# A change to a kernel

A Trainium2 kernel in Tile. Each change is traced through the code before it is run; then its result is given, and at the end why.

## The inputs

The reference program's inputs, by name, type and shape:

~~~text
x: float32 [32, 128, 56, 56]
L0_conv_dw_weight: float32 [4, 128, 128]
L0_conv_dw_bias: float32 [4, 128]
L0_conv_fc1_w: float32 [33, 128]
L0_conv_fc1_b: float32 [33]
L0_conv_fc2_w: float32 [4, 33]
L0_conv_fc2_b: float32 [4]
L0_conv_ds_weight: float32 [128, 1, 3, 3]
L0_conv_ds_bias: float32 [128]
L1_conv_coeffs: float32 [10]
L2_conv_Wq: float32 [512, 64]
L2_conv_bq: float32 [512]
L2_conv_Wk: float32 [512, 64]
L2_conv_bk: float32 [512]
L2_conv_Wv: float32 [128, 128]
L2_conv_bv: float32 [128]
L2_conv_Wp: float32 [128, 1, 3, 3]
L2_conv_bp: float32 [128]
L3_conv_norm_w: float32 [128]
L3_conv_norm_b: float32 [128]
L3_conv_in_proj_w: float32 [512, 128]
L3_conv_conv_w: float32 [256, 4]
L3_conv_conv_b: float32 [256]
L3_conv_x_proj_w: float32 [40, 256]
L3_conv_dt_proj_w: float32 [256, 8]
L3_conv_dt_proj_b: float32 [256]
L3_conv_A_log: float32 [256, 16]
L3_conv_D: float32 [256]
L3_conv_out_proj_w: float32 [128, 256]
~~~

## The kernel

This version passes the check below.

~~~python
from contextlib import ExitStack
import numpy as np
import concourse.bass as bass
import concourse.tile as tile
from concourse import mybir
from concourse.bass import ds
from concourse.masks import make_identity
from concourse._compat import with_exitstack
F32 = mybir.dt.float32
AF = mybir.ActivationFunctionType
ALU = mybir.AluOpType
AX = mybir.AxisListType
P = 128
H = W = 56
L = H * W
ROWS = 8
CH = ROWS * W
NCH = L // CH
HALO = 5
PW = W + 2 * HALO
UNROLL = 2
KEXP = 4
HID = 33
TEMP = 34.0
DILATIONS = (1, 3, 5)
NSPL = 10
NKNOT = 14
GMIN, GMAX = -2.0, 2.0
SCH = 2 * W * 7
HEADS = 8
GRID = 8
P2 = GRID * GRID
D2 = L // HEADS
ATT_EPS = 1e-7
DI = 2
NST = 16
DTR = 8
DCONV = 4
GN_EPS = 1e-5
LN_EPS = 1e-5
@with_exitstack
def tile_conv_stack(ctx: ExitStack, tc: tile.TileContext, out: bass.AP, x: bass.AP, w: dict):
    nc = tc.nc
    B = x.shape[0]
    const = ctx.enter_context(tc.tile_pool(name="const", bufs=1))
    xpool = ctx.enter_context(tc.tile_pool(name="xpool", bufs=2))
    big = ctx.enter_context(tc.tile_pool(name="big", bufs=2))
    small = ctx.enter_context(tc.tile_pool(name="small", bufs=2))
    tmp = ctx.enter_context(tc.tile_pool(name="tmp", bufs=2))
    spl = ctx.enter_context(tc.tile_pool(name="spl", bufs=2))
    attp = ctx.enter_context(tc.tile_pool(name="attp", bufs=1))
    ssm = ctx.enter_context(tc.tile_pool(name="ssm", bufs=2))
    ps_mm = ctx.enter_context(tc.tile_pool(name="ps_mm", bufs=4, space=bass.MemoryType.PSUM))
    ps_bc = ctx.enter_context(tc.tile_pool(name="ps_bc", bufs=2, space=bass.MemoryType.PSUM))
    ps_y = ctx.enter_context(tc.tile_pool(name="ps_y", bufs=1, space=bass.MemoryType.PSUM))
    def load(name, shape, src=None):
        t = const.tile(list(shape), F32, tag=name, name=name)
        nc.sync.dma_start(t[:], w[name] if src is None else src)
        return t
    gmat = load("gmat", [P, P])
    dwT = load("dwT", [P, KEXP, P])
    dwb = load("dwb", [P, KEXP])
    fc1T = load("fc1T", [P, HID])
    fc1b = load("fc1b", [HID, 1])
    fc2T = load("fc2T", [HID, KEXP])
    fc2b = load("fc2b", [P, KEXP], w["fc2b"].to_broadcast([P, KEXP]))
    dsw = load("dsw", [P, 9])
    dsb = load("dsb", [P, 1])
    wqT = load("wqT", [P2 + 1, HEADS * P2])
    wkT = load("wkT", [P2 + 1, HEADS * P2])
    wv = load("wv", [P, P])
    wp = load("wp", [P, 9])
    bp = load("bp", [P, 1])
    normw = load("normw", [P, 1])
    normb = load("normb", [P, 1])
    inT = load("inT", [P, 2 * DI * P])
    convb = load("convb", [P, DI])
    xprojT = load("xprojT", [P, DI, P])
    dtT = load("dtT", [P, DI * P])
    dtb = load("dtb", [P, DI])
    amat = load("alog", [P, DI, NST])
    dvec = load("dvec", [P, DI])
    outT = load("outT", [P, DI, P])
    ident = const.tile([P, P], F32, name="ident")
    make_identity(nc, ident[:])
    jmat = const.tile([P, P], F32, name="jmat")
    nc.vector.memset(jmat[:], 1.0 / P)
    cent = const.tile([P, P], F32, name="cent")
    nc.vector.tensor_sub(cent[:], ident[:], jmat[:])
    mhalf = const.tile([P, 1], F32, name="mhalf")
    nc.vector.memset(mhalf[:], -0.5)
    one = const.tile([P, 1], F32, name="one")
    nc.vector.memset(one[:], 1.0)
    dsdiag = const.tile([P, 9, P], F32, name="dsdiag")
    wpdiag = const.tile([P, 9, P], F32, name="wpdiag")
    for t in range(9):
        nc.vector.tensor_scalar_mul(dsdiag[:, t, :], ident[:], dsw[:, t : t + 1])
        nc.vector.tensor_scalar_mul(wpdiag[:, t, :], ident[:], wp[:, t : t + 1])
    ddiag = const.tile([P, DI, P], F32, name="ddiag")
    for db in range(DI):
        nc.vector.tensor_scalar_mul(ddiag[:, db, :], ident[:], dvec[:, db : db + 1])
    dsbh = const.tile([P, 1], F32, name="dsbh")
    nc.vector.tensor_scalar_mul(dsbh[:], dsb[:], 0.5)
    convbh = const.tile([P, DI], F32, name="convbh")
    nc.vector.tensor_scalar_mul(convbh[:], convb[:], 0.5)
    NM = NKNOT - 2
    cpad = const.tile([P, NSPL + 4], F32, name="cpad")
    nc.vector.memset(cpad[:], 0.0)
    nc.sync.dma_start(cpad[:, 2 : 2 + NSPL], w["coeffs"].to_broadcast([P, NSPL]))
    pc = const.tile([P, NM], F32, name="pc")
    nc.vector.tensor_add(pc[:], cpad[:, 0:NM], cpad[:, 2 : 2 + NM])
    nc.vector.scalar_tensor_tensor(pc[:], cpad[:, 1 : 1 + NM], -2.0, pc[:], ALU.mult, ALU.add)
    nc.vector.tensor_scalar_mul(pc[:], pc[:], 1.0 / 6.0)
    qc = cpad[:, 1 : 1 + NM]
    clast = cpad[:, 1 + NSPL : 2 + NSPL]
    negm = const.tile([P, NM], F32, name="negm")
    for m in range(NM):
        nc.vector.memset(negm[:, m : m + 1], -float(m + 1))
    bv1 = const.tile([P, 2], F32, name="bv1")
    nc.vector.memset(bv1[:], 1.0)
    nc.sync.dma_start(bv1[:, 0:1], w["bv"])
    winT = const.tile([P, DCONV, DI * P], F32, name="winT")
    nc.sync.dma_start(winT[:], w["convwT"].to_broadcast([P, DCONV * DI * P]).rearrange("p (k e) -> p k e", k=DCONV))
    for k in range(DCONV):
        nc.vector.tensor_mul(winT[:, k, :], winT[:, k, :], inT[:, 0 : DI * P])
    wzT = inT[:, DI * P :]
    nc.scalar.activation(amat[:], amat[:], AF.Exp)
    nc.vector.tensor_scalar_mul(amat[:], amat[:], -1.0)
    pad = const.tile([P, PW, PW], F32, name="pad")
    nc.vector.memset(pad[:], 0.0)
    def psum(cols=CH, rows=P):
        t = ps_mm.tile([P, 512], F32, tag="mm", name="mm")
        return t[:rows, :cols]
    def group_stats(xt):
        st = small.tile([P, NCH, 6], F32, tag="st", name="st")
        for j in range(NCH):
            nc.vector.bn_stats(st[:, j, :], xt[:, j * CH : (j + 1) * CH])
        mv = small.tile([P, 2], F32, tag="mv", name="mv")
        nc.vector.bn_aggr(mv[:], st[:].rearrange("p a b -> p (a b)"))
        pm = psum(1)
        nc.tensor.matmul(pm, gmat[:], mv[:, 0:1], start=True, stop=True)
        mg = small.tile([P, 1], F32, tag="mg", name="mg")
        nc.vector.tensor_copy(mg[:], pm)
        dm = small.tile([P, 1], F32, tag="dm", name="dm")
        nc.vector.tensor_sub(dm[:], mv[:, 0:1], mg[:])
        vv = small.tile([P, 1], F32, tag="vv", name="vv")
        nc.vector.scalar_tensor_tensor(vv[:], dm[:], dm[:, 0:1], mv[:, 1:2], ALU.mult, ALU.add)
        pv = psum(1)
        nc.tensor.matmul(pv, gmat[:], vv[:], start=True, stop=True)
        ve = small.tile([P, 1], F32, tag="ve", name="ve")
        nc.vector.tensor_scalar_add(ve[:], pv, GN_EPS)
        rs = small.tile([P, 1], F32, tag="rs", name="rs")
        nc.gpsimd.tensor_tensor(rs[:], ve[:], mhalf[:], ALU.pow)
        return mg, rs, dm
    def normalize(dst, src, mg, rs):
        nc.vector.tensor_scalar(dst, src, mg[:, 0:1], rs[:, 0:1], ALU.subtract, ALU.mult)
    def silu(dst, ps, bias_half):
        v = tmp.tile([P, CH], F32, tag="v", name="v")
        t = tmp.tile([P, CH], F32, tag="t", name="t")
        nc.scalar.activation(v[:], ps, AF.Identity, bias=bias_half, scale=0.5)
        nc.scalar.activation(t[:], ps, AF.Tanh, bias=bias_half, scale=0.5)
        nc.vector.scalar_tensor_tensor(dst, t[:], 1.0, v[:], ALU.add, ALU.mult)
    def depthwise(j, dil, diag):
        ps = psum()
        for t in range(9):
            r0 = HALO + j * ROWS + (t // 3 - 1) * dil
            c0 = HALO + (t % 3 - 1) * dil
            nc.tensor.matmul(
                ps.rearrange("p (r c) -> p r c", c=W),
                diag[:, t, :],
                pad[:, r0 : r0 + ROWS, c0 : c0 + W],
                start=(t == 0),
                stop=(t == 8),
            )
        return ps
    def dynamic_conv(xt):
        mg, rs, dm = group_stats(xt)
        pooled = small.tile([P, 1], F32, tag="pooled", name="pooled")
        nc.vector.tensor_mul(pooled[:], dm[:], rs[:])
        ph = psum(1, HID)
        nc.tensor.matmul(ph, fc1T[:], pooled[:], start=True, stop=True)
        hid = small.tile([HID, 1], F32, tag="hid", name="hid")
        nc.vector.tensor_scalar(hid[:], ph, fc1b[:, 0:1], 0.0, ALU.add, ALU.max)
        pl = psum(KEXP)
        nc.tensor.matmul(pl, hid[:].to_broadcast([HID, P]), fc2T[:], start=True, stop=True)
        att = small.tile([P, KEXP], F32, tag="att", name="att")
        nc.vector.tensor_add(att[:], pl, fc2b[:])
        mx = small.tile([P, 1], F32, tag="mx", name="mx")
        nc.vector.tensor_reduce(mx[:], att[:], AX.X, ALU.max)
        nc.vector.tensor_scalar(att[:], att[:], mx[:, 0:1], 1.0 / TEMP, ALU.subtract, ALU.mult)
        nc.scalar.activation(att[:], att[:], AF.Exp)
        nc.vector.tensor_reduce(mx[:], att[:], AX.X, ALU.add)
        nc.vector.reciprocal(mx[:], mx[:])
        nc.vector.tensor_scalar_mul(att[:], att[:], mx[:, 0:1])
        aggT = small.tile([P, P], F32, tag="aggT", name="aggT")
        nc.vector.tensor_scalar_mul(aggT[:], dwT[:, 0, :], att[:, 0:1])
        for k in range(1, KEXP):
            nc.vector.scalar_tensor_tensor(aggT[:], dwT[:, k, :], att[:, k : k + 1], aggT[:], ALU.mult, ALU.add)
        prod = small.tile([P, KEXP], F32, tag="attb", name="attb")
        nc.vector.tensor_mul(prod[:], att[:], dwb[:])
        aggb = small.tile([P, 1], F32, tag="aggb", name="aggb")
        nc.vector.tensor_reduce(aggb[:], prod[:], AX.X, ALU.add)
        for j in range(NCH):
            xn = tmp.tile([P, CH], F32, tag="xn", name="xn")
            normalize(xn[:], xt[:, j * CH : (j + 1) * CH], mg, rs)
            ps = psum()
            nc.tensor.matmul(ps, aggT[:], xn[:], start=True, stop=True)
            r0 = HALO + j * ROWS
            nc.scalar.activation(
                pad[:, r0 : r0 + ROWS, HALO : HALO + W],
                ps.rearrange("p (r c) -> p r c", c=W),
                AF.Identity,
                bias=aggb[:, 0:1],
            )
        for j in range(NCH):
            cols = slice(j * CH, (j + 1) * CH)
            for dil in DILATIONS:
                ps = depthwise(j, dil, dsdiag)
                g = tmp.tile([P, CH], F32, tag="g", name="g")
                silu(g[:], ps, dsbh[:, 0:1])
                nc.gpsimd.tensor_add(xt[:, cols], xt[:, cols], g[:])
    def spline(xt):
        mg, rs, _ = group_stats(xt)
        for j in range(L // SCH):
            xs = xt[:, j * SCH : (j + 1) * SCH]
            u = spl.tile([P, SCH], F32, tag="u", name="u")
            normalize(u[:], xs, mg, rs)
            nc.vector.tensor_scalar(u[:], u[:], GMIN, GMAX, ALU.max, ALU.min)
            wgt = spl.tile([P, SCH], F32, tag="wgt", name="wgt")
            nc.vector.tensor_scalar(wgt[:], u[:], GMAX, clast, ALU.is_ge, ALU.mult)
            nc.gpsimd.tensor_add(xs, xs, wgt[:])
            nc.vector.tensor_scalar(u[:], u[:], -GMIN, (NKNOT - 1) / (GMAX - GMIN), ALU.add, ALU.mult)
            for m in range(NM):
                hat = spl.tile([P, SCH], F32, tag="hat", name="hat")
                nc.scalar.activation(hat[:], u[:], AF.Abs, bias=negm[:, m : m + 1])
                nc.scalar.activation(hat[:], hat[:], AF.Relu, bias=one[:, 0:1], scale=-1.0)
                wgt = spl.tile([P, SCH], F32, tag="wgt", name="wgt")
                nc.scalar.activation(wgt[:], hat[:], AF.Square)
                nc.vector.tensor_scalar(wgt[:], wgt[:], pc[:, m : m + 1], qc[:, m : m + 1], ALU.mult, ALU.add)
                nc.vector.tensor_mul(wgt[:], wgt[:], hat[:])
                nc.gpsimd.tensor_add(xs, xs, wgt[:])
    def linear_attention(xt):
        mg, rs, _ = group_stats(xt)
        xn = big.tile([P, L + DCONV - 1], F32, tag="big", name="xn2")[:, :L]
        normalize(xn, xt[:], mg, rs)
        s1 = attp.tile([P, H * GRID], F32, tag="s1", name="s1")
        nc.vector.tensor_reduce(s1[:], xn.rearrange("p (a b) -> p a b", b=W // GRID), AX.X, ALU.add)
        s2 = attp.tile([P, GRID, GRID], F32, tag="s2", name="s2")
        nc.vector.tensor_reduce(
            s2[:], s1[:].rearrange("p (a r b) -> p a b r", a=GRID, b=GRID), AX.X, ALU.add
        )
        pt = psum(P, P2)
        nc.tensor.transpose(pt, s2[:].rearrange("p a b -> p (a b)"), ident[:])
        poolT = attp.tile([P2 + 1, P], F32, tag="poolT", name="poolT")
        nc.scalar.activation(poolT[:P2, :], pt, AF.Copy, scale=float(GRID * GRID) / L)
        nc.vector.memset(poolT[P2 : P2 + 1, :], 1.0)
        pk = psum(HEADS * P2)
        nc.tensor.matmul(pk, poolT[:], wkT[:], start=True, stop=True)
        k = attp.tile([P, HEADS * P2], F32, tag="k", name="k")
        nc.scalar.activation(k[:], pk, AF.Relu)
        qT = attp.tile([P2, HEADS, P], F32, tag="qT", name="qT")
        for g in range(2):
            pq = psum(4 * P, P2)
            for i in range(4):
                h = 4 * g + i
                nc.tensor.matmul(
                    pq[:, i * P : (i + 1) * P], wqT[:, h * P2 : (h + 1) * P2], poolT[:], start=True, stop=True
                )
            nc.scalar.activation(
                qT[:, 4 * g : 4 * g + 4, :].rearrange("p a b -> p (a b)"), pq, AF.Relu
            )
        pw = psum(HEADS * P2)
        nc.tensor.matmul(pw, wv[:], k[:], start=True, stop=True)
        wk = attp.tile([P, HEADS * P2], F32, tag="wk", name="wk")
        nc.vector.tensor_copy(wk[:], pw)
        pb = psum(2 * HEADS, P2)
        for h in range(HEADS):
            nc.tensor.matmul(
                pb[:, 2 * h : 2 * h + 2], k[:, h * P2 : (h + 1) * P2], bv1[:], start=True, stop=True
            )
        kb = attp.tile([P2, 2 * HEADS], F32, tag="kb", name="kb")
        nc.vector.tensor_copy(kb[:], pb)
        pd = psum(HEADS)
        for h in range(HEADS):
            nc.tensor.matmul(
                pd[:, h : h + 1], qT[:, h, :], kb[:, 2 * h + 1 : 2 * h + 2], start=True, stop=True
            )
        rden = attp.tile([P, HEADS], F32, tag="rden", name="rden")
        nc.vector.tensor_scalar_add(rden[:], pd, ATT_EPS)
        nc.vector.reciprocal(rden[:], rden[:])
        for h in range(HEADS):
            px = psum(D2, P2)
            nc.tensor.matmul(
                px, wk[:, h * P2 : (h + 1) * P2], xn[:, h * D2 : (h + 1) * D2], start=True, stop=True
            )
            kx = attp.tile([P2, D2], F32, tag="kx", name="kx", bufs=2)
            nc.scalar.activation(kx[:], px, AF.Identity, bias=kb[:, 2 * h : 2 * h + 1])
            pa = psum(D2)
            nc.tensor.matmul(pa, qT[:, h, :], kx[:], start=True, stop=True)
            r0 = HALO + h * (D2 // W)
            nc.vector.tensor_scalar_mul(
                pad[:, r0 : r0 + D2 // W, HALO : HALO + W],
                pa.rearrange("p (r c) -> p r c", c=W),
                rden[:, h : h + 1],
            )
        for j in range(NCH):
            cols = slice(j * CH, (j + 1) * CH)
            ps = depthwise(j, 1, wpdiag)
            nc.vector.scalar_tensor_tensor(xt[:, cols], ps, bp[:, 0:1], xt[:, cols], ALU.add, ALU.add)
    def mamba(xt, dst):
        mg, rs, _ = group_stats(xt)
        xn = big.tile([P, L + DCONV - 1], F32, tag="big", name="xn3")
        var = big.tile([P, L + DCONV - 1], F32, tag="big", name="var")[:, :L]
        nc.vector.memset(xn[:, : DCONV - 1], 0.0)
        xc0 = xn[:, DCONV - 1 :]
        for j in range(NCH):
            cols = slice(j * CH, (j + 1) * CH)
            xg = tmp.tile([P, CH], F32, tag="xn", name="xg")
            normalize(xg[:], xt[:, cols], mg, rs)
            pc_ = psum()
            nc.tensor.matmul(pc_, cent[:], xg[:], start=True, stop=True)
            sq = tmp.tile([P, CH], F32, tag="g", name="sq")
            nc.scalar.activation(sq[:], pc_, AF.Square)
            nc.vector.tensor_copy(xc0[:, cols], pc_)
            pv = psum()
            nc.tensor.matmul(pv, jmat[:], sq[:], start=True, stop=True)
            nc.vector.tensor_scalar_add(var[:, cols], pv, LN_EPS)
        nc.scalar.activation(var, var, AF.Ln)
        nc.scalar.activation(var, var, AF.Exp, scale=-0.5)
        nc.vector.tensor_mul(xc0, xc0, var)
        nc.vector.tensor_scalar(xc0, xc0, normw[:, 0:1], normb[:, 0:1], ALU.mult, ALU.add)
        last = small.tile([P, NST, DI], F32, tag="last", name="last")
        for j in range(NCH):
            cols = slice(j * CH, (j + 1) * CH)
            xc = ssm.tile([P, DI, CH], F32, tag="xc", name="xc")
            sz = ssm.tile([P, DI, CH], F32, tag="sz", name="sz")
            for db in range(DI):
                ch = slice(db * P, (db + 1) * P)
                ps = psum()
                for k in range(DCONV):
                    nc.tensor.matmul(
                        ps, winT[:, k, ch], xn[:, j * CH + k : j * CH + k + CH], start=(k == 0), stop=(k == DCONV - 1)
                    )
                silu(xc[:, db, :], ps, convbh[:, db : db + 1])
                ps = psum()
                nc.tensor.matmul(ps, wzT[:, ch], xc0[:, cols], start=True, stop=True)
                silu(sz[:, db, :], ps, 0.0)
            ps = psum()
            for db in range(DI):
                nc.tensor.matmul(ps, xprojT[:, db, :], xc[:, db, :], start=(db == 0), stop=(db == DI - 1))
            dbl = ssm.tile([P, CH], F32, tag="dbl", name="dbl")
            nc.scalar.copy(dbl[:], ps)
            delta = ssm.tile([P, DI, CH], F32, tag="delta", name="delta")
            du = ssm.tile([P, DI, CH], F32, tag="du", name="du")
            for db in range(DI):
                ps = psum()
                nc.tensor.matmul(ps, dtT[:, db * P : (db + 1) * P], dbl[:], start=True, stop=True)
                nc.scalar.activation(du[:, db, :], ps, AF.Abs, bias=dtb[:, db : db + 1])
                nc.vector.tensor_scalar(delta[:, db, :], ps, dtb[:, db : db + 1], 0.0, ALU.add, ALU.max)
            nc.scalar.activation(du[:], du[:], AF.Exp, scale=-1.0)
            nc.scalar.activation(du[:], du[:], AF.Ln, bias=one[:, 0:1])
            nc.vector.tensor_add(delta[:], delta[:], du[:])
            nc.vector.tensor_mul(du[:], delta[:], xc[:])
            py = [ps_y.tile([P, 512], F32, tag=f"y{db}", name=f"y{db}")[:, :CH] for db in range(DI)]
            for db in range(DI):
                nc.tensor.matmul(py[db], ddiag[:, db, :], xc[:, db, :], start=True, stop=False)
            for n in range(NST):
                pb = ps_bc.tile([P, 512], F32, tag="bc", name="pb")[:, :CH]
                nc.tensor.matmul(
                    pb, ident[:, DTR + n : DTR + n + 1].to_broadcast([P, P]), dbl[:], start=True, stop=True
                )
                pcn = ps_bc.tile([P, 512], F32, tag="bc", name="pcn")[:, :CH]
                nc.tensor.matmul(
                    pcn,
                    ident[:, DTR + NST + n : DTR + NST + n + 1].to_broadcast([P, P]),
                    dbl[:],
                    start=True,
                    stop=True,
                )
                cs = ssm.tile([P, CH], F32, tag="cs", name="cs")
                nc.scalar.copy(cs[:], pcn)
                da = ssm.tile([P, DI, CH], F32, tag="da", name="da")
                for db in range(DI):
                    nc.scalar.activation(da[:, db, :], delta[:, db, :], AF.Exp, scale=amat[:, db, n : n + 1])
                dbu = ssm.tile([P, DI, CH], F32, tag="dbu", name="dbu")
                nc.vector.tensor_mul(dbu[:], du[:], pb.unsqueeze(1).to_broadcast([P, DI, CH]))
                hs = ssm.tile([P, DI, CH], F32, tag="hs", name="hs")
                for db in range(DI):
                    nc.vector.tensor_tensor_scan(
                        hs[:, db, :],
                        da[:, db, :],
                        dbu[:, db, :],
                        0.0 if j == 0 else last[:, n, db : db + 1],
                        ALU.mult,
                        ALU.add,
                    )
                if j < NCH - 1:
                    nc.gpsimd.tensor_copy(last[:, n, :], hs[:, :, CH - 1])
                hc = ssm.tile([P, DI, CH], F32, tag="hc", name="hc")
                nc.gpsimd.tensor_mul(hc[:], hs[:], cs[:].unsqueeze(1).to_broadcast([P, DI, CH]))
                for db in range(DI):
                    nc.tensor.matmul(py[db], ident[:], hc[:, db, :], start=False, stop=(n == NST - 1))
            for db in range(DI):
                nc.vector.tensor_mul(sz[:, db, :], sz[:, db, :], py[db])
            ps = psum()
            for db in range(DI):
                nc.tensor.matmul(ps, outT[:, db, :], sz[:, db, :], start=(db == 0), stop=(db == DI - 1))
            nc.vector.tensor_add(xt[:, cols], xt[:, cols], ps)
            nc.sync.dma_start(dst[:, cols], xt[:, cols])
    xv = x.rearrange("b c l -> c b l")
    ov = out.rearrange("b c l -> c b l")
    unroll = UNROLL if B % UNROLL == 0 else 1
    with tc.For_i(0, B, unroll) as i:
        for b in range(unroll):
            xt = xpool.tile([P, L], F32, tag="x", name="x")
            nc.sync.dma_start(xt[:], xv[:, ds(i + b, 1), :].squeeze(1))
            dynamic_conv(xt)
            spline(xt)
            linear_attention(xt)
            mamba(xt, ov[:, ds(i + b, 1), :].squeeze(1))
def _layout(a):
    c = np.ascontiguousarray
    group = np.kron(np.eye(P // 4, dtype=np.float32), np.full((4, 4), 0.25, np.float32))
    def halves(v):
        return c(np.moveaxis(v.reshape((DI, P) + v.shape[1:]), 0, 1))
    def padded(v, rows, cols):
        return c(np.pad(v, ((0, rows - v.shape[0]), (0, cols - v.shape[1]))))
    def biased(v, b):
        return c(np.concatenate([v.T, b[None, :]], 0))
    return {
        "gmat": group,
        "dwT": c(a["L0_conv_dw_weight"].transpose(2, 0, 1)),
        "dwb": c(a["L0_conv_dw_bias"].T),
        "fc1T": c(a["L0_conv_fc1_w"].T),
        "fc1b": a["L0_conv_fc1_b"].reshape(HID, 1),
        "fc2T": c(a["L0_conv_fc2_w"].T),
        "fc2b": a["L0_conv_fc2_b"].reshape(1, KEXP),
        "dsw": a["L0_conv_ds_weight"].reshape(P, 9),
        "dsb": a["L0_conv_ds_bias"].reshape(P, 1),
        "coeffs": a["L1_conv_coeffs"].reshape(1, NSPL),
        "wqT": biased(a["L2_conv_Wq"], a["L2_conv_bq"]),
        "wkT": biased(a["L2_conv_Wk"], a["L2_conv_bk"]),
        "wv": a["L2_conv_Wv"],
        "bv": a["L2_conv_bv"].reshape(P, 1),
        "wp": a["L2_conv_Wp"].reshape(P, 9),
        "bp": a["L2_conv_bp"].reshape(P, 1),
        "normw": a["L3_conv_norm_w"].reshape(P, 1),
        "normb": a["L3_conv_norm_b"].reshape(P, 1),
        "inT": c(a["L3_conv_in_proj_w"].T),
        "convwT": c(a["L3_conv_conv_w"].T).reshape(1, DCONV * DI * P),
        "convb": halves(a["L3_conv_conv_b"]),
        "xprojT": halves(padded(a["L3_conv_x_proj_w"].T, DI * P, P)),
        "dtT": padded(a["L3_conv_dt_proj_w"].T, P, DI * P),
        "dtb": halves(a["L3_conv_dt_proj_b"]),
        "alog": halves(a["L3_conv_A_log"]),
        "dvec": halves(a["L3_conv_D"]),
        "outT": halves(c(a["L3_conv_out_proj_w"].T)),
    }
def kernel(**inputs):
    import concourse.bacc as bacc
    from concourse.bass_utils import run_bass_kernel_spmd
    a = {k: np.asarray(v) for k, v in inputs.items()}
    x = np.ascontiguousarray(a["x"])
    B = x.shape[0]
    arrays = {"x_dram": x.reshape(B, P, L)}
    for k, v in _layout(a).items():
        arrays[f"{k}_dram"] = v
    nc = bacc.Bacc("TRN2", target_bir_lowering=False, num_devices=1)
    aps = {
        k: nc.dram_tensor(k, v.shape, mybir.dt.from_np(v.dtype), kind="ExternalInput").ap() for k, v in arrays.items()
    }
    out = nc.dram_tensor("out_dram", (B, P, L), F32, kind="ExternalOutput").ap()
    w = {k[: -len("_dram")]: v for k, v in aps.items()}
    with tile.TileContext(nc) as tc:
        tile_conv_stack(tc, out, w.pop("x"), w)
    r = run_bass_kernel_spmd(nc, [arrays], core_ids=[0])
    return r.results[0]["out_dram"].reshape(x.shape)
~~~

## The check

Each version is built for the chip and then run in the instruction-level simulator with its race detector on. The run must end, and the outputs must be finite and agree with the reference within bounds. A version can fail by a data race, a semaphore race, a deadlock, NaN or inf, wrong values, a read of memory that it has not written, or a refusal by the build. The simulator fills memory that was never written with NaN and refuses most reads of bytes that still belong to an earlier tile. Tile gives a tile its slot at its first write; tiles of one tag take their slots in the order in which the code first writes them, while other ready work may be reordered; a deadlock over slots is found when the kernel is built.

## Change 1, to the kernel above

~~~diff
--- before.py
+++ after.py
@@ -18,7 +18,8 @@
 NCH = L // CH
 HALO = 5
 PW = W + 2 * HALO
-UNROLL = 2
+UNROLL = 4
+STEPS = 2
 KEXP = 4
 HID = 33
 TEMP = 34.0
@@ -212,6 +213,7 @@
                 AF.Identity,
                 bias=aggb[:, 0:1],
             )
+            yield
         for j in range(NCH):
             cols = slice(j * CH, (j + 1) * CH)
             for dil in DILATIONS:
@@ -219,6 +221,7 @@
                 g = tmp.tile([P, CH], F32, tag="g", name="g")
                 silu(g[:], ps, dsbh[:, 0:1])
                 nc.gpsimd.tensor_add(xt[:, cols], xt[:, cols], g[:])
+                yield
     def spline(xt):
         mg, rs, _ = group_stats(xt)
         for j in range(L // SCH):
@@ -239,6 +242,7 @@
                 nc.vector.tensor_scalar(wgt[:], wgt[:], pc[:, m : m + 1], qc[:, m : m + 1], ALU.mult, ALU.add)
                 nc.vector.tensor_mul(wgt[:], wgt[:], hat[:])
                 nc.gpsimd.tensor_add(xs, xs, wgt[:])
+                yield
     def linear_attention(xt):
         mg, rs, _ = group_stats(xt)
         xn = big.tile([P, L + DCONV - 1], F32, tag="big", name="xn2")[:, :L]
@@ -288,6 +292,7 @@
         rden = attp.tile([P, HEADS], F32, tag="rden", name="rden")
         nc.vector.tensor_scalar_add(rden[:], pd, ATT_EPS)
         nc.vector.reciprocal(rden[:], rden[:])
+        yield
         for h in range(HEADS):
             px = psum(D2, P2)
             nc.tensor.matmul(
@@ -303,121 +308,165 @@
                 pa.rearrange("p (r c) -> p r c", c=W),
                 rden[:, h : h + 1],
             )
+            yield
         for j in range(NCH):
             cols = slice(j * CH, (j + 1) * CH)
             ps = depthwise(j, 1, wpdiag)
             nc.vector.scalar_tensor_tensor(xt[:, cols], ps, bp[:, 0:1], xt[:, cols], ALU.add, ALU.add)
-    def mamba(xt, dst):
+            yield
+    def layer_norm(xt):
         mg, rs, _ = group_stats(xt)
         xn = big.tile([P, L + DCONV - 1], F32, tag="big", name="xn3")
         var = big.tile([P, L + DCONV - 1], F32, tag="big", name="var")[:, :L]
         nc.vector.memset(xn[:, : DCONV - 1], 0.0)
-        xc0 = xn[:, DCONV - 1 :]
+        body = xn[:, DCONV - 1 :]
         for j in range(NCH):
             cols = slice(j * CH, (j + 1) * CH)
             xg = tmp.tile([P, CH], F32, tag="xn", name="xg")
             normalize(xg[:], xt[:, cols], mg, rs)
-            pc_ = psum()
-            nc.tensor.matmul(pc_, cent[:], xg[:], start=True, stop=True)
+            pm = psum()
+            nc.tensor.matmul(pm, cent[:], xg[:], start=True, stop=True)
             sq = tmp.tile([P, CH], F32, tag="g", name="sq")
-            nc.scalar.activation(sq[:], pc_, AF.Square)
-            nc.vector.tensor_copy(xc0[:, cols], pc_)
+            nc.scalar.activation(sq[:], pm, AF.Square)
+            nc.vector.tensor_copy(body[:, cols], pm)
             pv = psum()
             nc.tensor.matmul(pv, jmat[:], sq[:], start=True, stop=True)
             nc.vector.tensor_scalar_add(var[:, cols], pv, LN_EPS)
+            yield
         nc.scalar.activation(var, var, AF.Ln)
         nc.scalar.activation(var, var, AF.Exp, scale=-0.5)
-        nc.vector.tensor_mul(xc0, xc0, var)
-        nc.vector.tensor_scalar(xc0, xc0, normw[:, 0:1], normb[:, 0:1], ALU.mult, ALU.add)
-        last = small.tile([P, NST, DI], F32, tag="last", name="last")
-        for j in range(NCH):
-            cols = slice(j * CH, (j + 1) * CH)
-            xc = ssm.tile([P, DI, CH], F32, tag="xc", name="xc")
-            sz = ssm.tile([P, DI, CH], F32, tag="sz", name="sz")
+        nc.vector.tensor_mul(body, body, var)
+        nc.vector.tensor_scalar(body, body, normw[:, 0:1], normb[:, 0:1], ALU.mult, ALU.add)
+        yield
+        return xn
+    def ssm_inputs(xn, j):
+        xc = ssm.tile([P, DI, CH], F32, tag="xc", name="xc")
+        sz = ssm.tile([P, DI, CH], F32, tag="sz", name="sz")
+        for db in range(DI):
+            ch = slice(db * P, (db + 1) * P)
+            ps = psum()
+            for k in range(DCONV):
+                nc.tensor.matmul(
+                    ps, winT[:, k, ch], xn[:, j * CH + k : j * CH + k + CH], start=(k == 0), stop=(k == DCONV - 1)
+                )
+            silu(xc[:, db, :], ps, convbh[:, db : db + 1])
+            yield
+            ps = psum()
+            c0 = j * CH + DCONV - 1
+            nc.tensor.matmul(ps, wzT[:, ch], xn[:, c0 : c0 + CH], start=True, stop=True)
+            silu(sz[:, db, :], ps, 0.0)
+            yield
+        ps = psum()
+        for db in range(DI):
+            nc.tensor.matmul(ps, xprojT[:, db, :], xc[:, db, :], start=(db == 0), stop=(db == DI - 1))
+        dbl = ssm.tile([P, CH], F32, tag="dbl", name="dbl")
+        nc.scalar.copy(dbl[:], ps)
+        yield
+        delta = ssm.tile([P, DI, CH], F32, tag="delta", name="delta")
+        du = ssm.tile([P, DI, CH], F32, tag="du", name="du")
+        for db in range(DI):
+            ps = psum()
+            nc.tensor.matmul(ps, dtT[:, db * P : (db + 1) * P], dbl[:], start=True, stop=True)
+            nc.scalar.activation(du[:, db, :], ps, AF.Abs, bias=dtb[:, db : db + 1])
+            nc.vector.tensor_scalar(delta[:, db, :], ps, dtb[:, db : db + 1], 0.0, ALU.add, ALU.max)
+            yield
+        nc.scalar.activation(du[:], du[:], AF.Exp, scale=-1.0)
+        nc.scalar.activation(du[:], du[:], AF.Ln, bias=one[:, 0:1])
+        nc.vector.tensor_add(delta[:], delta[:], du[:])
+        nc.vector.tensor_mul(du[:], delta[:], xc[:])
+        yield
+        return xc, sz, dbl, delta, du
+    def scan_chunk(xt, dst, last, j, ins, behind):
+        xc, sz, dbl, delta, du = ins
+        cols = slice(j * CH, (j + 1) * CH)
+        py = [ps_y.tile([P, 512], F32, tag=f"y{db}", name=f"y{db}")[:, :CH] for db in range(DI)]
+        for db in range(DI):
+            nc.tensor.matmul(py[db], ddiag[:, db, :], xc[:, db, :], start=True, stop=False)
+        def add_state(hc, n):
             for db in range(DI):
-                ch = slice(db * P, (db + 1) * P)
-                ps = psum()
-                for k in range(DCONV):
-                    nc.tensor.matmul(
-                        ps, winT[:, k, ch], xn[:, j * CH + k : j * CH + k + CH], start=(k == 0), stop=(k == DCONV - 1)
-                    )
-                silu(xc[:, db, :], ps, convbh[:, db : db + 1])
-                ps = psum()
-                nc.tensor.matmul(ps, wzT[:, ch], xc0[:, cols], start=True, stop=True)
-                silu(sz[:, db, :], ps, 0.0)
-            ps = psum()
+                nc.tensor.matmul(py[db], ident[:], hc[:, db, :], start=False, stop=(n == NST - 1))
+        pending = None
+        for n in range(NST):
+            rows = []
+            for r in (DTR + n, DTR + NST + n):
+                pb = ps_bc.tile([P, 512], F32, tag="bc", name="pb")[:, :CH]
+                nc.tensor.matmul(pb, ident[:, r : r + 1].to_broadcast([P, P]), dbl[:], start=True, stop=True)
+                rows.append(pb)
+            cs = ssm.tile([P, CH], F32, tag="cs", name="cs")
+            nc.scalar.copy(cs[:], rows[1])
+            da = ssm.tile([P, DI, CH], F32, tag="da", name="da")
             for db in range(DI):
-                nc.tensor.matmul(ps, xprojT[:, db, :], xc[:, db, :], start=(db == 0), stop=(db == DI - 1))
-            dbl = ssm.tile([P, CH], F32, tag="dbl", name="dbl")
-            nc.scalar.copy(dbl[:], ps)
-            delta = ssm.tile([P, DI, CH], F32, tag="delta", name="delta")
-            du = ssm.tile([P, DI, CH], F32, tag="du", name="du")
+                nc.scalar.activation(da[:, db, :], delta[:, db, :], AF.Exp, scale=amat[:, db, n : n + 1])
+            dbu = ssm.tile([P, DI, CH], F32, tag="dbu", name="dbu")
+            nc.vector.tensor_mul(dbu[:], du[:], rows[0].unsqueeze(1).to_broadcast([P, DI, CH]))
+            hs = ssm.tile([P, DI, CH], F32, tag="hs", name="hs")
             for db in range(DI):
-                ps = psum()
-                nc.tensor.matmul(ps, dtT[:, db * P : (db + 1) * P], dbl[:], start=True, stop=True)
-                nc.scalar.activation(du[:, db, :], ps, AF.Abs, bias=dtb[:, db : db + 1])
-                nc.vector.tensor_scalar(delta[:, db, :], ps, dtb[:, db : db + 1], 0.0, ALU.add, ALU.max)
-            nc.scalar.activation(du[:], du[:], AF.Exp, scale=-1.0)
-            nc.scalar.activation(du[:], du[:], AF.Ln, bias=one[:, 0:1])
-            nc.vector.tensor_add(delta[:], delta[:], du[:])
-            nc.vector.tensor_mul(du[:], delta[:], xc[:])
-            py = [ps_y.tile([P, 512], F32, tag=f"y{db}", name=f"y{db}")[:, :CH] for db in range(DI)]
-            for db in range(DI):
-                nc.tensor.matmul(py[db], ddiag[:, db, :], xc[:, db, :], start=True, stop=False)
-            for n in range(NST):
-                pb = ps_bc.tile([P, 512], F32, tag="bc", name="pb")[:, :CH]
-                nc.tensor.matmul(
-                    pb, ident[:, DTR + n : DTR + n + 1].to_broadcast([P, P]), dbl[:], start=True, stop=True
+                nc.vector.tensor_tensor_scan(
+                    hs[:, db, :],
+                    da[:, db, :],
+                    dbu[:, db, :],
+                    0.0 if j == 0 else last[:, n, db : db + 1],
+                    ALU.mult,
+                    ALU.add,
                 )
-                pcn = ps_bc.tile([P, 512], F32, tag="bc", name="pcn")[:, :CH]
-                nc.tensor.matmul(
-                    pcn,
-                    ident[:, DTR + NST + n : DTR + NST + n + 1].to_broadcast([P, P]),
-                    dbl[:],
-                    start=True,
-                    stop=True,
-                )
-                cs = ssm.tile([P, CH], F32, tag="cs", name="cs")
-                nc.scalar.copy(cs[:], pcn)
-                da = ssm.tile([P, DI, CH], F32, tag="da", name="da")
-                for db in range(DI):
-                    nc.scalar.activation(da[:, db, :], delta[:, db, :], AF.Exp, scale=amat[:, db, n : n + 1])
-                dbu = ssm.tile([P, DI, CH], F32, tag="dbu", name="dbu")
-                nc.vector.tensor_mul(dbu[:], du[:], pb.unsqueeze(1).to_broadcast([P, DI, CH]))
-                hs = ssm.tile([P, DI, CH], F32, tag="hs", name="hs")
-                for db in range(DI):
-                    nc.vector.tensor_tensor_scan(
-                        hs[:, db, :],
-                        da[:, db, :],
-                        dbu[:, db, :],
-                        0.0 if j == 0 else last[:, n, db : db + 1],
-                        ALU.mult,
-                        ALU.add,
-                    )
-                if j < NCH - 1:
-                    nc.gpsimd.tensor_copy(last[:, n, :], hs[:, :, CH - 1])
-                hc = ssm.tile([P, DI, CH], F32, tag="hc", name="hc")
-                nc.gpsimd.tensor_mul(hc[:], hs[:], cs[:].unsqueeze(1).to_broadcast([P, DI, CH]))
-                for db in range(DI):
-                    nc.tensor.matmul(py[db], ident[:], hc[:, db, :], start=False, stop=(n == NST - 1))
-            for db in range(DI):
-                nc.vector.tensor_mul(sz[:, db, :], sz[:, db, :], py[db])
-            ps = psum()
-            for db in range(DI):
-                nc.tensor.matmul(ps, outT[:, db, :], sz[:, db, :], start=(db == 0), stop=(db == DI - 1))
-            nc.vector.tensor_add(xt[:, cols], xt[:, cols], ps)
-            nc.sync.dma_start(dst[:, cols], xt[:, cols])
+            if j < NCH - 1:
+                nc.gpsimd.tensor_copy(last[:, n, :], hs[:, :, CH - 1])
+            hc = ssm.tile([P, DI, CH], F32, tag="hc", name="hc")
+            nc.gpsimd.tensor_mul(hc[:], hs[:], cs[:].unsqueeze(1).to_broadcast([P, DI, CH]))
+            if pending is not None:
+                add_state(*pending)
+            pending = (hc, n)
+            behind()
+        add_state(*pending)
+        for db in range(DI):
+            nc.vector.tensor_mul(sz[:, db, :], sz[:, db, :], py[db])
+        ps = psum()
+        for db in range(DI):
+            nc.tensor.matmul(ps, outT[:, db, :], sz[:, db, :], start=(db == 0), stop=(db == DI - 1))
+        nc.vector.tensor_add(xt[:, cols], xt[:, cols], ps)
+        nc.sync.dma_start(dst[:, cols], xt[:, cols])
+    def until_scan(src):
+        xt = xpool.tile([P, L], F32, tag="x", name="x")
+        nc.sync.dma_start(xt[:], src)
+        yield from dynamic_conv(xt)
+        yield from spline(xt)
+        yield from linear_attention(xt)
+        xn = yield from layer_norm(xt)
+        ins = yield from ssm_inputs(xn, 0)
+        return xt, xn, ins
+    class Pieces:
+        def __init__(self, gen):
+            self.gen, self.result, self.done = gen, None, gen is None
+        def step(self):
+            if not self.done:
+                try:
+                    next(self.gen)
+                except StopIteration as e:
+                    self.result, self.done = e.value, True
+        def finish(self):
+            while not self.done:
+                self.step()
+            return self.result
     xv = x.rearrange("b c l -> c b l")
     ov = out.rearrange("b c l -> c b l")
-    unroll = UNROLL if B % UNROLL == 0 else 1
+    unroll = next(u for u in (UNROLL, 2, 1) if B % u == 0)
     with tc.For_i(0, B, unroll) as i:
+        def image(v, b):
+            return v[:, ds(i + b, 1), :].squeeze(1)
+        ready = Pieces(until_scan(image(xv, 0))).finish()
         for b in range(unroll):
-            xt = xpool.tile([P, L], F32, tag="x", name="x")
-            nc.sync.dma_start(xt[:], xv[:, ds(i + b, 1), :].squeeze(1))
-            dynamic_conv(xt)
-            spline(xt)
-            linear_attention(xt)
-            mamba(xt, ov[:, ds(i + b, 1), :].squeeze(1))
+            xt, xn, ins = ready
+            later = Pieces(until_scan(image(xv, b + 1)) if b + 1 < unroll else None)
+            last = small.tile([P, NST, DI], F32, tag="last", name="last")
+            for j in range(NCH):
+                following = Pieces(ssm_inputs(xn, j + 1) if j + 1 < NCH else None)
+                def behind():
+                    following.step()
+                    for _ in range(STEPS):
+                        later.step()
+                scan_chunk(xt, image(ov, b), last, j, ins, behind)
+                ins = following.finish()
+            ready = later.finish()
 def _layout(a):
     c = np.ascontiguousarray
     group = np.kron(np.eye(P // 4, dtype=np.float32), np.full((4, 4), 0.25, np.float32))
~~~

### Trace

**Step 1. The diff in order.**
- Constants: `UNROLL = 4`, new `STEPS = 2`. No pool line changes: `big`, `ssm`, `tmp`, `xpool` stay at 2 slots, `ps_mm` at 4, `ps_bc` at 2, `ps_y` at 1 per tag.
- `dynamic_conv`, `spline`, `linear_attention` gain `yield`s.
- `mamba` splits into `layer_norm` (tag `big` twice, tags `xn`, `g`, `mm`, and those of `group_stats`), `ssm_inputs` (tags `xc`, `sz`, `dbl`, `delta`, `du`, `v`, `t`, `mm`) and `scan_chunk` (tags `bc`, `y0`, `y1`, `cs`, `da`, `dbu`, `hs`, `hc`, `mm`).
- In `scan_chunk` the accumulation of `hc` lags one state; `behind()` runs once per state.
- `until_scan` and `Pieces` drive an image's front part as a generator.
- The loop scans image b while it emits `ssm_inputs(xn, j + 1)` and the front of image b+1.

**Step 2. Is the lagged accumulation still complete?** `pending = (hc, n)` is set each trip and `add_state(*pending)` runs on the next trip. n=0 adds nothing, n=1 adds state 0, n=15 adds state 14, and the call after the loop adds state 15 with `stop=(n == NST - 1)` true. The start flag is only on the `ddiag` matmul. Tag `hc` has 2 slots: hc(2) needs hc(0) released, and hc(0)'s matmuls are emitted in trip n=1. All sixteen states arrive.

**Step 3. Do `behind` and the generators bind the right objects?** `behind` reads `following` when called, within the same j, so it steps the generator for j+1. `Pieces(None)` is done at once. `ins = following.finish()` gives None only after j=6, where `xt, xn, ins = ready` replaces it. `return xn` reaches `xn = yield from layer_norm(xt)`. Binding is sound.

**Step 4. How far ahead does image b+1 get, in steps?** The yields of `until_scan`:
- `dynamic_conv`: 7 + 7·3 = 28.
- `spline`: 3136/784 = 4 pieces, 12 each: 48, total 76.
- `linear_attention`: 1 + 8 + 7 = 16, total 92.
- `layer_norm`: 7 + 1 = 8, total 100.
- `ssm_inputs`: 2·2 + 1 + 2 + 1 = 8, total 108.

Each scan chunk calls `behind` 16 times, two `later` steps each: 32 steps per chunk. Steps 1–32 are in j=0, 33–64 in j=1, 65–96 in j=2, 97–128 in j=3. Step 93 resumes after yield 92 and enters `layer_norm` of b+1. It is in j=2, and 92 = 64 + 28 puts it at n=14. The last layer-norm step, 100, is in j=3 at n=1.

**Step 5. When does image b last read its own `xn`?** `following = Pieces(ssm_inputs(xn, j + 1)...)` takes one step per state. The input for chunk 6 is emitted during j=5; its reads are `xn[:, j * CH + k : j * CH + k + CH]` and `xn[:, c0 : c0 + CH]`. The chunk-6 reads are therefore in the code well after step 93. So xn3(b) keeps its `big` slot through j=3 and j=4.

**Step 6. Does tag `big` have room?** First writes in code order: xn3(b), var(b), xn2(b+1), xn3(b+1), var(b+1). Two slots.
- xn3(b) takes one and holds it until the j=5 reads of step 5.
- var(b) takes the other; `nc.vector.tensor_mul(body, body, var)` is its last reader, so it is freed before the scan.
- xn2(b+1) takes that slot. Its last reader is the head loop's `xn[:, h * D2 : (h + 1) * D2]`, at h=7, before step 86.
- xn3(b+1), first written by `nc.vector.memset(xn[:, : DCONV - 1], 0.0)` at step 93, takes the freed slot and keeps it until image b+1 is scanned.
- var(b+1), first written by `nc.vector.tensor_scalar_add(var[:, cols], pv, LN_EPS)` at step 93, finds xn3(b) and xn3(b+1) both live.

Three live tiles want two slots. var(b+1) must wait for the chunk-6 reads of xn3(b), which the code writes later. Whether reordering can save it is the next question.

**Step 7. Can the chunk-6 reads be hoisted ahead of var(b+1)?** Each such matmul writes a fresh `psum()` tile, tag `mm`, 4 slots, given in first-write order. Between step 93 and j=5 the code writes all of `layer_norm` of b+1: pm0, pv0, pm1, pv1, and so on to pv6. Each pv is read only by the write to `var`, so pv0 cannot be released while var(b+1) has no slot. The pm tiles can be released, since `sq` and `body` do not need var. The chunks do not wait on one another for anything else, so pv0, pv1, pv2 and pv3 come to hold all four slots and pm4 cannot be written. A chunk-6 `ps` follows pm4 in the tag order and cannot overtake it.

The cycle: var(b+1) waits for release of xn3(b); that waits for chunk-6 matmuls; those wait for an `mm` slot behind pm4; pm4 waits for a pv; the pv waits for var(b+1).

**Step 8. Is there a second tie?** Tag `xc` orders xc(b+1, 0), written at step 101 in j=3 n=2, before xc(b, 5) in j=4 and xc(b, 6) in j=5. xc(b+1, 0) needs the normalized xn3(b+1), hence var(b+1). So even with unlimited `mm` slots, chunks 5 and 6 of image b could not write `xc`. In `ssm_inputs` that blocks the db=0 silu whose psum tile must be drained, and the later chunk-6 reads queue behind it as well. The wait closes twice.

**Step 9. Does the cycle depend on the batch?** `unroll = next(u for u in (UNROLL, 2, 1) if B % u == 0)`. With unroll 4 or 2, b=0 has a `later`, and the numbers above hold. Only an odd B gives unroll 1 and no overlap. The inputs give `x` as [32, 128, 56, 56], so B is 32, which is even.

**Step 10. Remaining places.** `pad` is used only by the front part, and image b's scan does not read it, so one front at a time owns it. `xpool` holds xt(b) and xt(b+1); xt(b+2) comes after image b's last chunk in the code. `last` is one tile per image, two slots, and its j=0 reads are replaced by `0.0`. PSUM banks are 4 + 2 + 2 = 8, unchanged. GpSimd gets no new PSUM operand; the Trainium skill's PSUM page bars those, and `cs` still goes through SBUF. These close.

**Step 11. Weighing.** No value or unwritten-read fault was found. The slot cycle over `big`, closed through `mm` and again through `xc`, holds on every schedule for an even batch, and it would be met when the kernel is built. The forecast is a deadlock.

Verdict before the run: it deadlocks (chance of passing: 4 in 100).

### Result

The version deadlocked.

~~~text
DeadlockException: Deadlock detected!
Tile x_5271 (needed by I-5272, InstDMACopy from kernel.py::430) is waiting for a slot of tag 'x' (without tag= or offset=, a tile's tag is its name) of pool 'xpool' (bufs=2); all of that tag's slots are held by x_1503, x_221.
Tile var_3669 (needed by I-3680, InstTensorScalarPtr from kernel.py::334) is waiting for a slot of tag 'big' of pool 'big' (bufs=2); all of that tag's slots are held by xn3_1337, xn3_3668.
Tile xg_3818 (needed by I-3819, InstTensorScalarPtr from kernel.py::157) is waiting for a slot of tag 'xn' of pool 'tmp' (bufs=2); all of that tag's slots are held by xg_3772, xg_3782.
Tile mm_3734 (needed by I-3735, InstMatmult from kernel.py::425) is waiting for a slot of tag 'mm' (without tag= or offset=, a tile's tag is its name) of pool 'ps_mm' (bufs=4); all of that tag's slots are held by mm_3678, mm_3688, mm_3717, mm_3727.
If the tiles on a line above must be live at the same time, raise bufs= for their tag or give some of them another tag.
  line 523, in kernel: with tile.TileContext(nc) as tc:
~~~

## Trying a fix

Steps 6 and 7 found this: var_3669 is var(b+1), and xn3_1337 and xn3_3668 are image b's and b+1's normalized tiles. The four held mm tiles fit pv0 to pv3; mm_3734 is likely chunk 2's outT output, ahead of pm4. A repair must delay step 93 past image b's last xn reads.

~~~diff
--- before.py
+++ after.py
@@ -20,5 +20,5 @@
 PW = W + 2 * HALO
 UNROLL = 4
-STEPS = 2
+STEPS = 1
 KEXP = 4
 HID = 33
~~~

One step per state gives 16 per chunk: step 93 falls in j=5 at n=12, after chunk 6's last xn reads at n=3. Both big slots are then released by earlier code. Steps 101 to 108 fall in j=6, where no following chunk competes for ssm slots. The 112 steps cover the front, and finish takes any rest. Memory is unchanged. The remaining risk is a value or build fault that the deadlock hid. Chance of passing: 92 in 100.

The patched version passed the check.

The run confirms that one step per state cures the deadlock over slots; the patched version was not run on a chip. It gives up two steps per state and spreads the front over all seven chunks. "A repair must delay step 93" is too strong: a per-chunk variance tile in another tag could, in principle, also avoid the third live `big` tile. That was not run.

## Why change 1 failed

The deciding rule, stated by the check, is that tiles of one tag are first written in code order, and it follows that a wait for a slot ends only if the reads that release the slot can run without a tile that stands, in any tag, behind one that needs the waiting tile. In the original kernel `mamba` of one image was fully emitted before the next image's tiles, so no next-image tile stood ahead of these reads.

On a chip. The build stops while the instructions are being ordered, so no program exists and nothing reaches a chip.

The trace in hindsight. Steps 5 to 7 decided it, and the step counts recount correctly.

Step 7: "The chunks do not wait on one another for anything else" is false. Tags `xn` and `g` have two slots, and xg_3818 waits for one. "pm4 waits for a pv" skips the head of the queue: mm_3734 comes before pm4. Counted back from the load at line 430, line 425 is the `outT` matmul. The number of mm_3734 lies between xn3_3668, of step 93 in j=2, and xg_3818, which the layer norm writes at step 99 in j=3 at the latest, so it is chunk 2's.

Step 8 reaches a true end with a wrong link: `silu` drains its psum tile into `v` and `t`, which need no `xc`, and chunk 6's matmuls that read xn3 need none either, so the order of `xc` alone does not hold xn3. The order of `mm` does, with any number of slots: the next image's first `winT` psum tile, written at step 101 in j=3, needs the normalized xn3_3668 and so var_3669, and chunk 6's psum tiles come after it in that tag. In the patched version the next image's `xc` comes at j=6, n=4, after all of the current image's.

Step 9's B of 32 fits the message: a third `x` tile in the loop body means unroll 4, so B is a multiple of 4.

To carry over. When a change interleaves the next item's front part with the current item's tail, count at which step each tag's next tile is first written, and check that the last readers of the tile whose slot it needs are emitted earlier or can be moved ahead without queueing, in any tag, behind a tile that waits for it.
